# A change to a kernel

A Trainium2 kernel in raw Bass. Each change is traced through the code before it is run; then its result is given, and at the end why.

## The inputs

From the reference program:

~~~python
kernel_name = 'mk_flamingo_gated_d1_seqx_r4_4848b8'
~~~

The reference program's inputs, by name, type and shape:

~~~text
x: float32 [16, 112, 512]
ctx_2048: float32 [16, 375, 512]
mask_BxS2_ik0: int32 [16, 375]
g_xattn: float32 [1]
g_ffn: float32 [1]
L0_xattn_Wq: float32 [512, 512]
L0_xattn_bq: float32 [512]
L0_xattn_Wk: float32 [512, 512]
L0_xattn_bk: float32 [512]
L0_xattn_Wv: float32 [512, 512]
L0_xattn_bv: float32 [512]
L0_xattn_Wo: float32 [512, 512]
L0_xattn_bo: float32 [512]
L0_xattn_ln_gamma: float32 [512]
L0_xattn_ln_beta: float32 [512]
L0_xattn_residual_scale: float32 []
L0_ffn_lut: float32 [16]
L0_ffn_gate_idx: int32 [1376, 512]
L0_ffn_up_idx: int32 [1376, 512]
L0_ffn_down_idx: int32 [512, 1376]
~~~

## The kernel

This version passes the check below. Parts that the changes do not touch are left out, as marked.

~~~python
from contextlib import ExitStack
import concourse.bass as bass
from concourse import mybir
B, S, T, H, NH = 16, 112, 375, 512, 16
INTER = 1376
P = 128
HD = H // NH
KT = H // P
HG = P // HD
NG = NH // HG
TT = 3
TP = T // TT
TE = T + 1
ROWS = B * S
CB = 4
NC = B // CB
CH = CB * S
GC = HG * S
JT = -(-INTER // P)
JW = [min(P, INTER - j * P) for j in range(JT)]
JCOL = [j * (2 * KT * P + H) for j in range(JT)]
WCOLS = JCOL[-1] + 2 * KT * JW[-1] + H
LATE = 2
LATE_COL = JCOL[JT - LATE]
LB = 2
LP = LATE_COL // (B * LB)
LW = LB * LP
assert LW * B == LATE_COL
LATE_PIECES = [(n, LATE_COL + n * LP, min(LP, WCOLS - LATE_COL - n * LP)) for n in range(-(-(WCOLS - LATE_COL) // LP))]
LUT = 16
NPAIR = LUT // 2
MASK_BITS = 14
EPS_LN = 1e-5
EPS_PROBS = 1e-8
SCORE_SCALE = HD ** -0.5
CLIP_HI = float(2.718281828459045 ** 50.0)
CLIP_LO = float(2.718281828459045 ** -50.0)
RES_MAX = 0.3
def flamingo_kernel(nc, ins, out_t):
    fp32, fp32r, bf16 = mybir.dt.float32, mybir.dt.float32r, mybir.dt.bfloat16
    i32, u16 = mybir.dt.int32, mybir.dt.uint16
    ALU = mybir.AluOpType
    ACT = mybir.ActivationFunctionType
    def need(engine, sem, value):
        if isinstance(value, int) and value <= 0:
            return
        assert isinstance(value, int) or value.min_val > 0
        engine.wait_ge(sem, value)
    def need_apart(engine, sem, value):
        need(engine, sem, value)
        engine.nop(nofuse=True)
    q_dram = nc.dram_tensor("q_parts", (P, 2, NG, ROWS), fp32, kind="Internal").ap()
    w_dram = nc.dram_tensor("w_parts", (P, 2, WCOLS), fp32, kind="Internal").ap()
    xn_dram = nc.dram_tensor("xn_parts", (P, 2, KT, ROWS), fp32, kind="Internal").ap()
    x1_dram = nc.dram_tensor("x1_rows_t", (P, KT, ROWS), fp32, kind="Internal").ap()
    top = ExitStack()
    with top:
        def sb(stack, name, shape, dt=fp32):
            return stack.enter_context(nc.sbuf_tensor(name, shape, dt))
        def ps(stack, name, shape, dt=fp32):
            return stack.enter_context(nc.psum_tensor(name, shape, dt))
        def sem(name):
            return top.enter_context(nc.semaphore(name))
        work = [ps(top, f"work{i}", [P, 512]) for i in range(2)]
# ... lines 65 to 67 left out
        ident = sb(top, "ident", [P, P])
        neg_half = sb(top, "neg_half", [P, CB])
        lut = sb(top, "lut", [P, LUT])
        lut_step = sb(top, "lut_step", [P, NPAIR])
        gates = sb(top, "gates", [P, 2])
        tanh_g = sb(top, "tanh_g", [P, 2])
        res = sb(top, "res", [P, 2])
        CT = KT * TE
        ROW_COLS = 2 * KT * CH
        TILE = JCOL[1]
        early = sb(top, "early", [P, max(4 * CT, ROW_COLS + 2 * TILE)], fp32r)
        ctx_t = [[early[:, (2 * s + i) * CT:(2 * s + i + 1) * CT].rearrange("p (k t) -> p k t", k=KT)
                  for i in range(2)] for s in range(2)]
        xf0 = early[:, 0:ROW_COLS]
        w_first = [early[:, ROW_COLS + a * TILE:ROW_COLS + (a + 1) * TILE] for a in range(2)]
        att = ExitStack()
        wk = [sb(att, f"wk{i}", [P, KT, H], fp32r) for i in range(2)]
        wv = [sb(att, f"wv{i}", [P, KT, H], fp32r) for i in range(2)]
        wo = [sb(att, f"wo{i}", [P, KT, H], fp32r) for i in range(2)]
        ctx_in = sb(att, "ctx_in", [P, KT, T])
        bq = sb(att, "bq", [P, KT])
        bk = sb(att, "bk", [P, KT])
        bv = sb(att, "bv", [P, NG])
        bo = sb(att, "bo", [P, H])
        gamma = sb(att, "gamma", [P, H])
        beta = sb(att, "beta", [P, H])
        mask = sb(att, "mask", [TP, TT, B], i32)
        prob_cap = sb(att, "prob_cap", [TP, TT, B])
        pre = ExitStack()
        stage = [sb(pre, f"stage{i}", [P, KT, H]) for i in range(2)]
# ... lines 98 to 113 left out
        wf_loaded = [sem(f"wf_loaded{j}") for j in range(JT - LATE)]
# ... lines 115 to 176 left out
        def lookup_hi(act, r, n, k, width):
            act.wait_ge(picked, 7 * (n + 1))
            need(act, w_stored[k], 32 * r)
            nc.scalar.activation(w_hi[k][:, 0:width], w_val[k][:, 0:width], ACT.Copy).then_inc(w_hi_done, 1)
        def lookup_lo(pool, n, k, width):
            pool.wait_ge(w_hi_done, n + 1)
            nc.gpsimd.tensor_tensor(w_lo[k][:, 0:width], w_val[k][:, 0:width], w_hi[k][:, 0:width],
                                    ALU.subtract).then_inc(w_lo_done, 1)
        def lookup_store(sp, n, k, width, col):
            sp.wait_ge(w_lo_done, n + 1)
            sp.dma_start(w_dram[:, 0, bass.ds(col, width)], w_hi[k][:, 0:width].bitcast(fp32))\
                .then_inc(w_stored[k], 16)
            sp.dma_start(w_dram[:, 1, bass.ds(col, width)], w_lo[k][:, 0:width].bitcast(fp32))\
                .then_inc(w_stored[k], 16)
        N_CONST = 11
        hs_banks = score_ps + pv_ps
        with nc.Block() as block:
            @block.sync
            def _(sp):
# ... lines 196 to 198 left out
                for tile, name in ((bq, "bq"), (bk, "bk"), (bv, "bv"), (bo, "bo"), (gamma, "gamma"), (beta, "beta"),
                                   (lut, "lut")):
                    sp.dma_start(tile[:], ins[name]).then_inc(c_const, 16)
                sp.dma_start(gates[:, 0:1], ins["g_xattn"]).then_inc(c_const, 16)
                sp.dma_start(gates[:, 1:2], ins["g_ffn"]).then_inc(c_const, 16)
                sp.dma_start(res[:, 0:1], ins["res"]).then_inc(c_const, 16)
                sp.dma_start(mask[:], ins["mask"]).then_inc(c_const, 16)
                sp.dma_start(stage[1][:], ins["wk"]).then_inc(c_w[1], 16)
                sp.wait_ge(wq_lo, 1)
                sp.dma_start(stage[0][:], ins["wv"]).then_inc(c_w[0], 16)
# ... lines 209 to 211 left out
                for c in range(NC):
                    for m in range(KT):
# ... lines 214 to 216 left out
                        if m == 2 and c == 0:
                            sp.wait_ge(w_lo_pool, 1)
                            sp.dma_start(stage[1][:], ins["wo"]).then_inc(c_w[1], 16)
                        if m == 3 and c == 0:
                            sp.wait_ge(hs_done, 2 * CB)
# ... lines 222 to 225 left out
            def _(pool):
# ... lines 227 to 232 left out
                def normalise(c):
                    pool.wait_ge(q_stats, 2 * CB * (c + 1))
                    nc.gpsimd.tensor_scalar(qvar[:], qmv[:, :, 1], EPS_LN, 1.0, ALU.add, ALU.mult).then_inc(q_pool, 1)
                    nc.gpsimd.tensor_scalar(qneg[:], qmv[:, :, 0], -1.0, 0.0, ALU.mult, ALU.add).then_inc(q_pool, 1)
                    pool.wait_ge(q_pool, 2 * (c + 1))
                    nc.gpsimd.tensor_tensor(qrstd[:], qvar[:], neg_half[0:S, :], ALU.pow).then_inc(q_rstd, 1)
                    pool.wait_ge(q_rstd, c + 1)
                    need(pool, hs_tr, KT * c)
                    for i in range(CB):
                        nc.gpsimd.tensor_scalar(hs[:, i, :], xq[c % 2][:, i, :], qneg[:, i:i + 1], qrstd[:, i:i + 1],
                                                ALU.add, ALU.mult).then_inc(hs_done, 1)
                def split_lo(i, dst):
                    pool.wait_ge(wsplit_hi, i + 1)
                    nc.gpsimd.tensor_tensor(dst[1][:], stage[i % 2][:], dst[0][:], ALU.subtract).then_inc(w_lo_pool, 1)
# ... lines 247 to 258 left out
                def split_hi(i, dst):
                    act.wait_ge(c_w[i % 2], 16 * (i // 2 + 1))
                    nc.scalar.activation(dst[0][:], stage[i % 2][:], ACT.Copy).then_inc(wsplit_hi, 1)
                def hs_high(c):
                    for k in range(KT):
                        act.wait_ge(hs_tr, KT * c + k + 1)
                        if k == 0:
                            need(act, q_mm, KT * (c - 1))
                        nc.scalar.activation(hs_t[c % 2][0][:, k, :], hs_banks[k][:, 0:CH], ACT.Copy).then_inc(hs_hi, 1)
# ... lines 268 to 287 left out
            def _(dve):
# ... lines 289 to 296 left out
                def hs_low(c):
                    for k in range(KT):
                        dve.wait_ge(hs_hi, KT * c + k + 1)
                        nc.vector.tensor_tensor(hs_t[c % 2][1][:, k, :], hs_banks[k][:, 0:CH], hs_t[c % 2][0][:, k, :],
                                                ALU.subtract).then_inc(hs_lo, 1)
# ... lines 302 to 323 left out
                for c in range(NC):
                    for m in range(KT):
# ... lines 326 to 328 left out
                        nc.vector.scalar_tensor_tensor(q_out[:, m % 2, 1, :], work[m % 2][:, 0:CH], bq[:, m:m + 1],
                                                       q_out[:, m % 2, 0, :], ALU.add, ALU.subtract).then_inc(q_lo, 1)
                        if m == 2 and c + 2 < NC:
                            stats(c + 2)
                dve.wait_ge(bo_mm, 1)
                nc.vector.tensor_tensor(bo[0:S, :], work[0][0:S, :], bo[0:S, :], ALU.add).then_inc(cap_done, 1)
            @block.tensor
            def _(pe):
# ... lines 337 to 381 left out
        att_p = [sb(att, f"att_p{i}", [P, NG, S], fp32r) for i in range(2)]
        xr = [sb(att, f"xr{s}", [S, H]) for s in range(2)]
        xb = sb(att, "xb", [S, H])
        delta = sb(att, "delta", [S, H])
# ... lines 386 to 399 left out
        v_copied = sem("v_copied")
# ... lines 401 to 408 left out
        o_mm = sem("o_mm")
        ln_dve = sem("ln_dve")
# ... lines 411 to 415 left out
        x1_tr = sem("x1_tr")
        x1_copied = sem("x1_copied")
        rows_stored = sem("rows_stored")
        inverted = sem("inverted")
        def by_pair(half, row, u):
            return pv_ps[half][row:row + HD, 0:4 * S].rearrange("p (g u s) -> p g u s", g=2, u=2)[:, :, u, :]
        LN = 7
        LNP = 7
        def live(b):
            return not isinstance(b, int) or 0 <= b < B
        def all_iterations(engine, iteration):
            for b in range(-1, 3):
                iteration(b, b % 2)
            with engine.Fori(3, B - 4, 2) as i:
                iteration(i, 1)
                iteration(i + 1, 0)
            for b in range(B - 3, B + 2):
                iteration(b, b % 2)
        with nc.Block() as block:
            @block.tensor
            def _(pe):
                def parts(out, left, right, n_of):
                    todo = [(a, b, k) for a, b in ((0, 0), (0, 1), (1, 0)) for k in range(KT)]
                    for n, (a, b, k) in enumerate(todo):
                        mm = nc.tensor.matmul(out, left(a, k), right(b, k), start=(n == 0), stop=(n == len(todo) - 1))
                        if n == len(todo) // 2 - 1:
                            yield mm
                    mm.then_inc(n_of, 1)
                    yield mm
                def k_unit(n, s, m):
                    if m == 0:
# ... lines 447 to 451 left out
                        else:
                            pe.wait_ge(ln_dve, LN * (n - 3) + 1)
                    elif m == 1:
                        need(pe, v_copied, TT * n)
                    else:
                        pe.wait_ge(k_lo, NG * n + m - 1)
                    bank = work[(m + 1) % 2]
                    return parts(bank[:, 0:TE], lambda a, k: wk[a][:, k, m * P:(m + 1) * P],
                                 lambda b, k: ctx_t[s][b][:, k, :], k_mm)
                def v_unit(n, s, t):
                    if t == 0:
                        pe.wait_ge(k_lo, NG * n + 4)
                    else:
                        pe.wait_ge(v_copied, TT * n + t)
                    return parts(work[0][0:TP, :], lambda a, k: ctx_t[s][a][:, k, t * TP:(t + 1) * TP],
                                 lambda b, k: wv[b][:, k, :], v_mm)
                def out_proj(b):
                    pe.wait_ge(att_lo, b + 1)
                    if isinstance(b, int) and b == 0:
                        pe.wait_ge(k_lo, NG * 2 + 3)
                    else:
                        pe.wait_ge(x1_copied, b)
                    for _ in parts(work[1][0:S, :], lambda a, k: att_p[a][:, k, :], lambda c, k: wo[c][:, k, :], o_mm):
                        pass
                def transposed(src, done):
                    for k in range(KT):
                        mm = nc.tensor.transpose(work[1][:, k * S:(k + 1) * S], src[:, k * P:(k + 1) * P],
                                                 ident[0:S, 0:S])
                    mm.then_inc(done, 1)
                def transpose_xn(b):
                    pe.wait_ge(ln_dve, LN * (b + 1))
                    if live(b + 3):
                        pe.wait_ge(k_lo, NG * (b + 3) + 3)
                    transposed(xn, xn_tr)
                def transpose_x1(b):
                    pe.wait_ge(xn_lo, b + 1)
                    transposed(x1, x1_tr)
                def scores(b, s, g, t):
                    i = TT * g + t
                    if i == 0:
                        pe.wait_ge(q_loaded, 64 * (b + 1))
                    if t == 0:
                        pe.wait_ge(k_lo, NG * b + g + 1)
                    need(pe, exp_done, TT * NG * b + i - 1)
                    for n, (a, c) in enumerate(((0, 0), (0, 1), (1, 0))):
                        mm = nc.tensor.matmul(score_ps[i % 2][0:TP, 0:GC], k_t[s][a][:, g, t * TP:(t + 1) * TP],
                                              q_blk[:, c, g, :], start=(n == 0), stop=(n == 2))
                    mm.then_inc(scores_done, 1)
                def pv(b, s, g):
                    pe.wait_ge(clip_done, TT * (NG * b + g + 1))
                    if g == 0:
                        pe.wait_ge(v_copied, TT * (b + 1))
                    if g % 2 == 0:
                        need(pe, divided, 4 * (2 * b + g // 2 - 1))
                    for u in range(2):
                        for t in range(TT):
                            for odd in range(2):
                                j = 2 * u + odd
                                h = HG * g + j
                                col = ((g % 2) * 2 + u) * S
                                mm = nc.tensor.matmul(pv_ps[g // 2][64 * odd:64 * odd + 64, col:col + S],
                                                      val[s][:, t, h // 2, odd:odd + 2, :],
                                                      prob[g % 2][:, t, j * S:(j + 1) * S],
                                                      start=(t == 0), stop=(t == TT - 1))
                    mm.then_inc(pv_done, 1)
                def iteration(b, s):
                    def project():
                        for m in range(NG):
                            yield from k_unit(b + 1, 1 - s, m)
                        for t in range(TT):
                            yield from v_unit(b + 1, 1 - s, t)
                    halves = project() if live(b + 1) else None
                    def half():
                        if halves:
                            next(halves)
                    def sc(g, t):
                        if live(b):
                            scores(b, s, g, t)
                    def out(g):
                        if live(b):
                            pv(b, s, g)
                    sc(0, 0); half(); sc(0, 1); half(); sc(0, 2)
                    sc(1, 0); half(); sc(1, 1); half(); sc(1, 2)
                    out(0); half()
                    sc(2, 0); half(); sc(2, 1); half(); sc(2, 2)
                    out(1); half()
                    if live(b - 2):
                        transpose_xn(b - 2)
                    sc(3, 0); half(); sc(3, 1); half(); sc(3, 2)
                    out(2)
                    if live(b - 2):
                        transpose_x1(b - 2)
                    half()
                    if live(b - 1):
                        out_proj(b - 1)
                    half()
                    out(3); half(); half()
                all_iterations(pe, iteration)
            @block.scalar
            def _(act):
                def split_ctx(n, s):
                    act.wait_ge(ctx_loaded, 16 * (n + 1))
                    need(act, v_mm, TT * (n - 1))
                    nc.scalar.activation(ctx_t[s][0][:, :, 0:T], ctx_in[:], ACT.Copy).then_inc(ctx_hi, 1)
                def key_hi(n, s, m):
                    act.wait_ge(k_mm, NG * n + m + 1)
                    if m == 0:
                        need(act, scores_done, TT * NG * (n - 1))
                    nc.scalar.activation(k_t[s][0][:, m, :], work[(m + 1) % 2][:, 0:TE], ACT.Identity,
                                         bias=bk[:, m:m + 1]).then_inc(k_hi, 1)
                def value(n, s, t):
                    act.wait_ge(v_mm, TT * n + t + 1)
                    if t == 0:
                        need(act, pv_done, NG * (n - 1))
                        if isinstance(n, int) and n < 2:
                            act.wait_ge(zeroed, 6)
                    nc.scalar.activation(val[s][:, t, :, 0:3:2, :], work[0][0:TP, :].rearrange(
                        "p (h o d) -> p h o d", o=2, d=HD), ACT.Copy).then_inc(v_copied, 1)
                def exp(b, g, t):
                    i = TT * g + t
                    act.wait_ge(scores_done, TT * NG * b + i + 1)
                    if t == 0:
                        need(act, pv_done, NG * b + g - 1)
                    nc.scalar.activation(prob[g % 2][:, t, :], score_ps[i % 2][0:TP, 0:GC], ACT.Exp,
                                         scale=SCORE_SCALE).then_inc(exp_done, 1)
                def sums(b, half):
                    act.wait_ge(pv_done, NG * b + 2 * half + 2)
                    need(act, divided, 4 * (2 * b + half - 1))
                    for odd in range(2):
                        for u in range(2):
                            q = HD * (2 * odd + u)
                            nc.scalar.activation(den[half][q:q + HD, :, :], by_pair(half, 32 + 32 * odd, u), ACT.Copy,
                                                 scale=1.0 + EPS_PROBS).then_inc(den_done, 1)
                def att_high(b):
                    act.wait_ge(divided, 8 * (b + 1))
                    need(act, o_mm, b)
                    nc.scalar.activation(att_p[0][:], att_t[:], ACT.Copy).then_inc(att_hi, 1)
                def xn_high(b):
                    act.wait_ge(xn_tr, b + 1)
                    need(act, rows_stored, 32 * b)
                    nc.scalar.activation(xn_p[:, 0, :, :], work[1][:, 0:KT * S].rearrange("p (k s) -> p k s", k=KT),
                                         ACT.Copy).then_inc(xn_hi, 1)
                def x1_copy(b):
                    act.wait_ge(x1_tr, b + 1)
                    nc.scalar.activation(x1_t[:], work[1][:, 0:KT * S].rearrange("p (k s) -> p k s", k=KT),
                                         ACT.Copy).then_inc(x1_copied, 1)
                def iteration(b, s):
                    steps = iter([(b, LB * b + k, k, LP, j) for k in range(LB) for j in range(NPAIR)])
                    def ex(g, t):
                        if live(b):
                            exp(b, g, t)
                    def look():
                        if live(b):
                            lookup_pair(act, *next(steps))
                    def kh(m):
                        if live(b + 1):
                            key_hi(b + 1, 1 - s, m)
                    def va(t):
                        if live(b + 1):
                            value(b + 1, 1 - s, t)
                    ex(0, 0); look(); ex(0, 1)
                    if live(b - 1):
                        lookup_hi(act, b - 1, LB * (b - 1) + 1, 1, LP)
                    kh(0); look(); ex(0, 2)
                    if live(b - 1):
                        sums(b - 1, 1)
                    look()
                    ex(1, 0); look(); ex(1, 1); look(); kh(1); ex(1, 2); look()
                    if live(b - 1):
                        att_high(b - 1)
                    if live(b + 2):
                        split_ctx(b + 2, s)
                    ex(2, 0); look(); kh(2); ex(2, 1); look(); ex(2, 2); look()
                    kh(3)
                    ex(3, 0)
                    if live(b):
                        sums(b, 0)
                    if live(b - 2):
                        xn_high(b - 2)
                    look(); ex(3, 1); look(); va(0); ex(3, 2); look(); look()
                    if live(b - 2):
                        x1_copy(b - 2)
                    look(); va(1)
                    if live(b):
                        lookup_hi(act, b, LB * b, 0, LP)
                    look(); look(); va(2)
                all_iterations(act, iteration)
            @block.vector
            def _(dve):
# ... lines 641 to 643 left out
                def clip(b, g, t):
                    dve.wait_ge(exp_done, TT * (NG * b + g) + t + 1)
                    p_ = prob[g % 2][:, t, :]
                    nc.vector.tensor_scalar(p_, p_, CLIP_LO, prob_cap[:, t, bass.ds(b, 1)], ALU.max, ALU.min)\
                        .then_inc(clip_done, 1)
                def key_lo(n, s, m):
                    dve.wait_ge(k_hi, NG * n + m + 1)
                    nc.vector.scalar_tensor_tensor(k_t[s][1][:, m, :], work[(m + 1) % 2][:, 0:TE],
                                                   bk[:, m:m + 1], k_t[s][0][:, m, :], ALU.add, ALU.subtract)\
                        .then_inc(k_lo, 1)
                def divide(b, half):
                    dve.wait_ge(den_done, 4 * (2 * b + half + 1))
                    nc.vector.reciprocal(den[half][:], den[half][:]).then_inc(inverted, 1)
                    dve.wait_ge(inverted, 2 * b + half + 1)
                    need(dve, att_lo, b)
                    for odd in range(2):
                        for u in range(2):
                            q = HD * (2 * odd + u)
                            nc.vector.tensor_tensor(att_t[q:q + HD, 2 * half:2 * half + 2, :],
                                                    by_pair(half, 96 * odd, u), den[half][q:q + HD, :, :],
                                                    ALU.mult).then_inc(divided, 1)
                def ln(b, k):
                    done = LN * b
                    if k == 0:
                        dve.wait_ge(o_mm, b + 1)
                        need(dve, ln_pool, LNP * (b - 1) + 5)
                        nc.vector.tensor_tensor(delta[:], work[1][0:S, :], bo[0:S, :], ALU.add).then_inc(ln_dve, 1)
                    elif k == 1:
                        need_apart(dve, ln_dve, done + 1)
                        nc.vector.bn_stats(stats_b[:, 0, :], delta[:]).then_inc(ln_dve, 1)
                    elif k == 2:
                        need_apart(dve, ln_dve, done + 2)
                        nc.vector.bn_aggr(mv[:, 0, :], stats_b[:, 0, :]).then_inc(ln_dve, 1)
                    elif k == 3:
                        dve.wait_ge(ln_pool, LNP * b + 3)
                        nc.vector.tensor_scalar(delta[:], delta[:], mv[:, 0, 0:1], rs_b[:, 2:3], ALU.subtract, ALU.mult)\
                            .then_inc(ln_dve, 1)
                    elif k == 4:
                        need_apart(dve, ln_pool, LNP * b + 5)
                        nc.vector.bn_stats(stats_b[:, 1, :], x1[:]).then_inc(ln_dve, 1)
                    elif k == 5:
                        need_apart(dve, ln_dve, done + 5)
                        nc.vector.bn_aggr(mv[:, 1, :], stats_b[:, 1, :]).then_inc(ln_dve, 1)
                    else:
                        dve.wait_ge(ln_pool, LNP * b + 7)
                        need(dve, xn_tr, b)
                        nc.vector.tensor_scalar(xn[:], x1[:], mv[:, 1, 0:1], rs_b[:, 4:5], ALU.subtract, ALU.mult)\
                            .then_inc(ln_dve, 1)
                def xn_low(b):
                    dve.wait_ge(xn_hi, b + 1)
                    nc.vector.tensor_tensor(xn_p[:, 1, :, :], work[1][:, 0:KT * S].rearrange("p (k s) -> p k s", k=KT),
                                            xn_p[:, 0, :, :], ALU.subtract).then_inc(xn_lo, 1)
                def iteration(b, s):
                    steps = iter([(b, LB * b + k, k, LP, j) for k in range(LB) for j in range(1, NPAIR)])
                    def cl(g, t):
                        if live(b):
                            clip(b, g, t)
                    def kl(m):
                        if live(b + 1):
                            key_lo(b + 1, 1 - s, m)
                    def look():
                        if live(b):
                            lookup_pick(dve, *next(steps))
                    def lns(b, *ks):
                        if live(b):
                            for k in ks:
                                ln(b, k)
                    cl(0, 0); lns(b - 2, 3); cl(0, 1); kl(0); cl(0, 2); look()
                    if live(b - 1):
                        divide(b - 1, 1)
                    cl(1, 0); cl(1, 1); look(); kl(1); look(); cl(1, 2); look(); lns(b - 2, 4, 5)
                    cl(2, 0); look(); kl(2); cl(2, 1); look(); lns(b - 2, 6); cl(2, 2); look(); kl(3)
                    cl(3, 0)
                    if live(b):
                        divide(b, 0)
                    look()
                    if live(b - 2):
                        xn_low(b - 2)
                    cl(3, 1); look(); cl(3, 2); look(); look()
                    lns(b - 1, 0); look(); lns(b - 1, 1); look(); lns(b - 1, 2); look()
                    if live(b + 1):
                        next_masks(b + 1)
                def next_masks(b):
                    dve.wait_ge(idx_loaded, 16 * (b + 1))
                    lookup_masks(dve, b, LB * b, LW)
                all_iterations(dve, iteration)
            @block.gpsimd
            def _(pool):
                def split_ctx(n, s):
                    pool.wait_ge(ctx_hi, n + 1)
                    nc.gpsimd.tensor_tensor(ctx_t[s][1][:, :, 0:T], ctx_in[:], ctx_t[s][0][:, :, 0:T], ALU.subtract)\
                        .then_inc(ctx_lo, 1)
                def add_beta(b, s):
                    pool.wait_ge(x_loaded[s], 16 * ((b + 2 - s) // 2) if isinstance(b, int) else 8 * (b + 2 - s))
                    need(pool, ln_pool, LNP * (b - 1) + 5)
                    nc.gpsimd.tensor_tensor(xb[:], xr[s][:], beta[0:S, :], ALU.add).then_inc(xb_done, 1)
                def att_low(b):
                    pool.wait_ge(att_hi, b + 1)
                    nc.gpsimd.tensor_tensor(att_p[1][:], att_t[:], att_p[0][:], ALU.subtract).then_inc(att_lo, 1)
                def ln(b, k):
                    done = LNP * b
# ... lines 745 to 755 left out
                    elif k == 3:
                        pool.wait_ge(ln_dve, LN * b + 4)
                        nc.gpsimd.tensor_tensor(delta[:], delta[:], gamma[0:S, :], ALU.mult).then_inc(ln_pool, 1)
                    elif k == 4:
                        pool.wait_ge(ln_pool, done + 4)
                        pool.wait_ge(xb_done, b + 1)
                        need(pool, x1_tr, b)
                        nc.gpsimd.tensor_tensor(x1[:], delta[:], xb[:], ALU.add).then_inc(ln_pool, 1)
                    elif k == 5:
                        need_apart(pool, ln_dve, LN * b + 6)
# ... lines 766 to 771 left out
                def iteration(b, s):
                    def lns(b, *ks):
                        if live(b):
                            for k in ks:
                                ln(b, k)
                    if live(b - 1):
                        lookup_lo(pool, LB * (b - 1) + 1, 1, LP)
                    lns(b - 2, 3, 4)
                    if live(b - 1):
                        att_low(b - 1)
                        add_beta(b - 1, 1 - s)
                    lns(b - 2, 5, 6)
                    if live(b + 2):
                        split_ctx(b + 2, s)
                    if live(b):
                        lookup_lo(pool, LB * b, 0, LP)
                    lns(b - 1, 0, 1, 2)
                all_iterations(pool, iteration)
            @block.sync
            def _(sp):
                def load_ctx(n):
                    need(sp, ctx_lo, n)
                    sp.dma_start(ctx_in[:], ins["ctx"][n]).then_inc(ctx_loaded, 16)
                def load_q(b):
                    need(sp, scores_done, TT * NG * b)
                    for j in range(HG):
                        sp.dma_start(q_blk[j * HD:(j + 1) * HD, :, :, j * S:(j + 1) * S].bitcast(fp32),
                                     q_dram[j * HD:(j + 1) * HD, :, :, bass.ds(b * S, S)]).then_inc(q_loaded, 16)
                def load_x(b, s):
                    need(sp, xb_done, b - 1)
                    sp.dma_start(xr[s][:], ins["x"][bass.ds(b * S, S), :]).then_inc(x_loaded[s], 16)
                def load_idx(b):
                    sp.wait_ge(bits_done, 2 * (b))
                    sp.dma_start(idx[:], ins["idx"][:, bass.ds(b * LW, LW)]).then_inc(idx_loaded, 16)
                def store_rows(b):
                    sp.wait_ge(xn_lo, b + 1)
                    sp.dma_start(xn_dram[:, :, :, bass.ds(b * S, S)].rearrange("p a k s -> p (a k) s"),
                                 xn_p[:].rearrange("p a k s -> p (a k) s").bitcast(fp32)).then_inc(rows_stored, 16)
                    sp.wait_ge(x1_copied, b + 1)
                    sp.dma_start(x1_dram[:, :, bass.ds(b * S, S)], x1_t[:]).then_inc(rows_stored, 16)
                def iteration(b, s):
                    if live(b + 3):
                        load_ctx(b + 3)
                    if live(b - 1):
                        lookup_store(sp, LB * (b - 1) + 1, 1, LP, (b - 1) * LW + LP)
                    if live(b + 1) and live(b):
                        load_idx(b + 1)
                        load_q(b + 1)
                        load_x(b + 1, 1 - s)
                    if isinstance(b, int) and b == B - 1:
                        sp.wait_ge(v_mm, TT * B)
                        sp.wait_ge(rows_stored, 32 * (B - 4))
                        sp.dma_start(xf0.rearrange("p (a s) -> p a s", s=CH).bitcast(fp32),
                                     xn_dram[:, :, :, 0:CH].rearrange("p a k s -> p (a k) s")).then_inc(xf_loaded[0], 16)
                        for k in range(LB):
                            sp.wait_ge(w_stored[k], 32 * (B - 2))
                        for a in range(2):
                            sp.dma_start(w_first[a].bitcast(fp32), w_dram[:, a, 0:TILE]).then_inc(wf_loaded[0], 16)
                    if live(b - 2):
                        store_rows(b - 2)
                    if live(b):
                        lookup_store(sp, LB * b, 0, LP, b * LW)
                load_ctx(1)
                sp.wait_ge(zeroed, 7)
                load_q(0)
                load_idx(0)
                load_x(0, 0)
                all_iterations(sp, iteration)
                for k in range(LB):
                    sp.wait_ge(w_stored[k], 32 * (B))
                sp.wait_ge(rows_stored, 32 * B)
        att.close()
        ffn = ExitStack()
        wf = [sb(ffn, f"wf{i}", [P, WCOLS - TILE], fp32r) for i in range(2)]
        xf = [xf0.rearrange("p (a k s) -> p a k s", a=2, k=KT), sb(ffn, "xf1", [P, 2, KT, CH], fp32r)[:]]
        x1f = sb(ffn, "x1f", [P, 2, KT, CH])
        idx2 = x1f[:].rearrange("p a k s -> p (a k s)")[:, 0:WCOLS - LATE_COL].bitcast(i32)
        silu = [sb(ffn, f"silu{s}", [P, CH]) for s in range(2)]
        hid = [sb(ffn, f"hid{s}", [P, CH]) for s in range(2)]
        hid_p = [[sb(ffn, f"hid_p{s}{i}", [P, CH], fp32r) for i in range(2)] for s in range(2)]
        bit0_2 = sb(ffn, "bit0_2", [P, LP], u16)
        pair_id2 = sb(ffn, "pair_id2", [P, LP], u16)
        pair_mask2 = sb(ffn, "pair_mask2", [P, NPAIR - 1, LP], u16)
        pair_val = [sb(ffn, f"pair_val{i}", [P, LP]) for i in range(2)]
        w_val2 = sb(ffn, "w_val2", [P, LP])
        x1f_loaded = [sem(f"x1f_loaded{s}") for s in range(2)]
        gate_mm = sem("gate_mm")
# ... lines 859 to 868 left out
        hid_hi = sem("hid_hi")
        hid_lo = sem("hid_lo")
        down_mm = sem("down_mm")
        down_all = sem("down_all")
        y_done = sem("y_done")
        y_stored = [sem(f"y_stored{s}") for s in range(2)]
        gate_ps, up_ps = work, score_ps
        acc = pv_ps + pair_ps
        PARTS = ((0, 0), (0, 1), (1, 0))
        LATE_RATE = 4
        FREE = 2
        def wf_cols(a, at, end):
            return w_first[a][:, at:end] if end <= TILE else wf[a][:, at - TILE:end - TILE]
        def gate_w(a, j, k):
            return wf_cols(a, JCOL[j] + k * JW[j], JCOL[j] + (k + 1) * JW[j])
        def up_w(a, j, k):
            return wf_cols(a, JCOL[j] + (KT + k) * JW[j], JCOL[j] + (KT + k + 1) * JW[j])
        def down_w(a, j, m):
            at = JCOL[j] + 2 * KT * JW[j] + m * P
            return wf_cols(a, at, at + P)[0:JW[j], :]
        with nc.Block() as block:
            @block.sync
            def _(sp):
                def load_xn(c, s):
                    sp.dma_start(xf[s].rearrange("p a k s -> p (a k) s").bitcast(fp32),
                                 xn_dram[:, :, :, bass.ds(c * CH, CH)].rearrange("p a k s -> p (a k) s"))\
                        .then_inc(xf_loaded[s], 16)
                def load_x1(c, s):
                    sp.dma_start(x1f[:, s, :, :], x1_dram[:, :, bass.ds(c * CH, CH)]).then_inc(x1f_loaded[s], 16)
                for j in range(1, JT - LATE):
                    for a in range(2):
                        sp.dma_start(wf_cols(a, JCOL[j], JCOL[j + 1]).bitcast(fp32), w_dram[:, a, JCOL[j]:JCOL[j + 1]])\
                            .then_inc(wf_loaded[j], 16)
                    if j == 1:
                        sp.dma_start(idx2, ins["idx"][:, LATE_COL:WCOLS]).then_inc(late_idx, 16)
                load_xn(1, 1)
                sp.wait_ge(late_bits, 2 * len(LATE_PIECES))
                load_x1(0, 0)
                load_x1(1, 1)
                for c in range(NC):
                    s = c % 2
                    sp.wait_ge(y_done, KT * (c + 2))
                    sp.dma_start(out_t[:, :, c * CH:(c + 1) * CH].rearrange("k p s -> p k s"), x1f[:, s, :, :])\
# ... lines 912 to 919 left out
            def _(pe):
                def up_units(c, s, j):
# ... lines 922 to 924 left out
                    if j < JT - LATE:
                        pe.wait_ge(wf_loaded[j], 32)
                    else:
                        end = JCOL[j + 1] if j + 1 < JT else WCOLS
                        pe.wait_ge(late_lo, -(-(end - LATE_COL) // LP))
                    for name, bank, wts, n_of, free, at in (
                            ("gate", gate_ps, gate_w, gate_mm, silu_done, JT * c + j - (j > 0) + FREE),
                            ("up", up_ps, up_w, up_mm, hid_done, JT * c + j - (j > 0) + FREE)):
                        pe.wait_ge(free, at)
                        for n, (a, b) in enumerate(PARTS):
                            for k in range(KT):
# ... lines 936 to 938 left out
                def down_units(c, s, j):
                    w = JW[j]
                    pe.wait_ge(hid_lo, JT * c + j + 1 + FREE)
                    if j == 0:
                        pe.wait_ge(y_done, KT * (c + 1))
# ... lines 944 to 950 left out
                def chunk(c, s):
                    for j in range(JT):
                        up_units(c, s, j)
                        if j > 0:
                            down_units(c, s, j - 1)
                    down_units(c, s, JT - 1)
# ... lines 957 to 961 left out
            def _(act):
                def silu_of(c, j):
                    w = JW[j]
                    act.wait_ge(gate_mm, JT * c + j + 1)
                    act.wait_ge(hid_done, JT * c + j - (j > 0) + FREE)
                    nc.scalar.activation(silu[j % 2][0:w, :], gate_ps[j % 2][0:w, 0:CH], ACT.Silu).then_inc(silu_done, 1)
                def high_of(c, j):
                    w = JW[j]
                    act.wait_ge(hid_done, JT * c + j + 1 + FREE)
                    act.wait_ge(down_mm, JT * c + j - (j > 0) + FREE)
                    nc.scalar.activation(hid_p[j % 2][0][0:w, :], hid[j % 2][0:w, :], ACT.Copy).then_inc(hid_hi, 1)
                def late_steps():
                    for n, col, width in LATE_PIECES:
                        for j in range(NPAIR):
                            if j == 0:
                                act.wait_ge(late_bits, 2 * n + 1)
                                need(act, late_lo, n)
                                out = w_val2
                            else:
                                need(act, late_picked, 7 * n + j - 2 - (j == 1))
                                out = pair_val[j % 2]
                            nc.scalar.activation(out[:, 0:width], bit0_2[:, 0:width], ACT.Identity,
                                                 scale=lut_step[:, j:j + 1], bias=lut[:, 2 * j:2 * j + 1])\
                                .then_inc(late_pair, 1)
                            yield
                        act.wait_ge(late_picked, 7 * (n + 1))
                        nc.scalar.activation(wf_cols(0, col, col + width), w_val2[:, 0:width], ACT.Copy).then_inc(late_hi, 1)
                        yield
                act.sem_inc(silu_done, FREE)
                late = late_steps()
                for j in range(JT):
                    for _ in range(LATE_RATE):
                        next(late, None)
                    silu_of(0, j)
                    for _ in range(LATE_RATE):
                        next(late, None)
                    high_of(0, j)
                with act.Fori(1, NC, 1) as c:
                    for j in range(JT):
                        silu_of(c, j)
                        high_of(c, j)
            @block.vector
            def _(dve):
                def late_steps():
                    for n, col, width in LATE_PIECES:
                        dve.wait_ge(late_idx, 16)
                        need(dve, late_pair, NPAIR * n)
                        at = col - LATE_COL
                        low = idx2.bitcast(u16)[:, 2 * at:2 * (at + width):2]
                        nc.vector.tensor_scalar(bit0_2[:, 0:width], low, 1, None, ALU.bitwise_and).then_inc(late_bits, 1)
                        nc.vector.tensor_scalar(pair_id2[:, 0:width], low, MASK_BITS, None, ALU.bitwise_and)\
                            .then_inc(late_bits, 1)
                        yield
                        dve.wait_ge(late_bits, 2 * n + 2)
                        for j in range(1, NPAIR):
                            nc.vector.tensor_scalar(pair_mask2[:, j - 1, 0:width], pair_id2[:, 0:width], float(2 * j),
                                                    None, ALU.is_equal).then_inc(late_masks, 1)
                        yield
                        dve.wait_ge(late_masks, 7 * (n + 1))
                        for j in range(1, NPAIR):
                            if j > 1:
                                dve.wait_ge(late_picked, 7 * n + j - 1)
                            dve.wait_ge(late_pair, NPAIR * n + j + 1)
                            nc.vector.copy_predicated(w_val2[:, 0:width], pair_mask2[:, j - 1, 0:width],
                                                      pair_val[j % 2][:, 0:width]).then_inc(late_picked, 1)
                            yield
                def hidden(c, j):
                    w = JW[j]
                    dve.wait_ge(silu_done, JT * c + j + 1 + FREE)
                    dve.wait_ge(up_mm, JT * c + j + 1)
                    dve.wait_ge(hid_lo, JT * c + j - (j > 0) + FREE)
                    nc.vector.tensor_tensor(hid[j % 2][0:w, :], silu[j % 2][0:w, :], up_ps[j % 2][0:w, 0:CH],
                                            ALU.mult).then_inc(hid_done, 1)
                def hidden_low(c, j):
                    w = JW[j]
                    dve.wait_ge(hid_hi, JT * c + j + 1)
                    nc.vector.tensor_tensor(hid_p[j % 2][1][0:w, :], hid[j % 2][0:w, :], hid_p[j % 2][0][0:w, :],
                                            ALU.subtract).then_inc(hid_lo, 1)
                def output(c, s):
                    dve.wait_ge(down_mm, JT * (c + 1) + FREE)
                    for m in range(KT):
                        nc.vector.scalar_tensor_tensor(x1f[:, s, m, :], acc[m][:, 0:CH], tanh_g[:, 1:2],
                                                       x1f[:, s, m, :], ALU.mult, ALU.add).then_inc(y_done, 1)
                dve.sem_inc(hid_done, FREE)
                dve.sem_inc(hid_lo, FREE)
                dve.sem_inc(y_done, KT)
                late = late_steps()
                for j in range(JT):
                    for _ in range(LATE_RATE):
                        next(late, None)
                    hidden(0, j)
                    for _ in range(LATE_RATE):
                        next(late, None)
                    hidden_low(0, j)
                output(0, 0)
                with dve.Fori(1, NC, 1) as c:
                    for j in range(JT):
                        hidden(c, j)
                        hidden_low(c, j)
                    output(c, c % 2)
            @block.gpsimd
            def _(pool):
                for n, col, width in LATE_PIECES:
                    pool.wait_ge(late_hi, n + 1)
                    nc.gpsimd.tensor_tensor(wf_cols(1, col, col + width), w_val2[:, 0:width],
                                            wf_cols(0, col, col + width), ALU.subtract).then_inc(late_lo, 1)
        ffn.close()
def kernel(**inputs):
# ... lines 1070 to 1076 left out
    def rows(v):
        return np.ascontiguousarray(np.broadcast_to(v.reshape(1, -1), (P, v.size)))
    def feature_major(w):
        return np.ascontiguousarray(w.T.reshape(KT, P, -1).transpose(1, 0, 2))
    def columns(v):
        return np.ascontiguousarray(v.reshape(KT, P).T)
# ... lines 1083 to 1113 left out
    ins = {n: nc.dram_tensor(f"in_{n}", v.shape, mb.dt.from_np(v.dtype), kind="ExternalInput").ap()
           for n, v in arrays.items()}
    out_t = nc.dram_tensor("out_t", (KT, P, ROWS), mb.dt.float32, kind="ExternalOutput").ap()
# ... lines 1117 to 1121 left out
~~~

## The check

Each version is built for the chip and then run in the instruction-level simulator with its race detector on. The run must end, and the outputs must be finite and agree with the reference within bounds. A version can fail by a data race, a semaphore race, a deadlock, NaN or inf, wrong values, a read of memory that it has not written, or a refusal by the build. The simulator fills memory that was never written with NaN and refuses most reads of bytes that still belong to an earlier tile.

## Change 1, to the kernel above

~~~diff
--- before.py
+++ after.py
@@ -80,8 +80,9 @@
                   for i in range(2)] for s in range(2)]
         xf0 = early[:, 0:ROW_COLS]
         w_first = [early[:, ROW_COLS + a * TILE:ROW_COLS + (a + 1) * TILE] for a in range(2)]
+        wk = [sb(top, f"wk{i}", [P, KT, H], fp32r) for i in range(2)]
+        w_second = [wk[a][:].rearrange("p k h -> p (k h)")[:, 0:TILE] for a in range(2)]
         att = ExitStack()
-        wk = [sb(att, f"wk{i}", [P, KT, H], fp32r) for i in range(2)]
         wv = [sb(att, f"wv{i}", [P, KT, H], fp32r) for i in range(2)]
         wo = [sb(att, f"wo{i}", [P, KT, H], fp32r) for i in range(2)]
         ctx_in = sb(att, "ctx_in", [P, KT, T])
@@ -423,6 +424,10 @@
         LNP = 7
         def live(b):
             return not isinstance(b, int) or 0 <= b < B
+        def is_last(b):
+            return isinstance(b, int) and b == B - 1
+        def out_bank(b):
+            return work[0] if is_last(b) else work[1]
         def all_iterations(engine, iteration):
             for b in range(-1, 3):
                 iteration(b, b % 2)
@@ -467,11 +472,13 @@
                                  lambda b, k: wv[b][:, k, :], v_mm)
                 def out_proj(b):
                     pe.wait_ge(att_lo, b + 1)
-                    if isinstance(b, int) and b == 0:
+                    if is_last(b):
+                        pe.wait_ge(v_copied, TT * B)
+                    elif isinstance(b, int) and b == 0:
                         pe.wait_ge(k_lo, NG * 2 + 3)
                     else:
                         pe.wait_ge(x1_copied, b)
-                    for _ in parts(work[1][0:S, :], lambda a, k: att_p[a][:, k, :], lambda c, k: wo[c][:, k, :], o_mm):
+                    for _ in parts(out_bank(b)[0:S, :], lambda a, k: att_p[a][:, k, :], lambda c, k: wo[c][:, k, :], o_mm):
                         pass
                 def transposed(src, done):
                     for k in range(KT):
@@ -530,6 +537,8 @@
                     def out(g):
                         if live(b):
                             pv(b, s, g)
+                    if is_last(b - 1):
+                        out_proj(b - 1)
                     sc(0, 0); half(); sc(0, 1); half(); sc(0, 2)
                     sc(1, 0); half(); sc(1, 1); half(); sc(1, 2)
                     out(0); half()
@@ -542,7 +551,7 @@
                     if live(b - 2):
                         transpose_x1(b - 2)
                     half()
-                    if live(b - 1):
+                    if live(b - 1) and not is_last(b - 1):
                         out_proj(b - 1)
                     half()
                     out(3); half(); half()
@@ -610,10 +619,12 @@
                         if live(b + 1):
                             value(b + 1, 1 - s, t)
                     ex(0, 0); look(); ex(0, 1)
+                    if is_last(b - 1):
+                        sums(b - 1, 1)
                     if live(b - 1):
                         lookup_hi(act, b - 1, LB * (b - 1) + 1, 1, LP)
                     kh(0); look(); ex(0, 2)
-                    if live(b - 1):
+                    if live(b - 1) and not is_last(b - 1):
                         sums(b - 1, 1)
                     look()
                     ex(1, 0); look(); ex(1, 1); look(); kh(1); ex(1, 2); look()
@@ -624,9 +635,11 @@
                     ex(2, 0); look(); kh(2); ex(2, 1); look(); ex(2, 2); look()
                     kh(3)
                     ex(3, 0)
+                    if is_last(b):
+                        xn_high(b - 2)
                     if live(b):
                         sums(b, 0)
-                    if live(b - 2):
+                    if live(b - 2) and not is_last(b):
                         xn_high(b - 2)
                     look(); ex(3, 1); look(); va(0); ex(3, 2); look(); look()
                     if live(b - 2):
@@ -667,7 +680,7 @@
                     if k == 0:
                         dve.wait_ge(o_mm, b + 1)
                         need(dve, ln_pool, LNP * (b - 1) + 5)
-                        nc.vector.tensor_tensor(delta[:], work[1][0:S, :], bo[0:S, :], ALU.add).then_inc(ln_dve, 1)
+                        nc.vector.tensor_tensor(delta[:], out_bank(b)[0:S, :], bo[0:S, :], ALU.add).then_inc(ln_dve, 1)
                     elif k == 1:
                         need_apart(dve, ln_dve, done + 1)
                         nc.vector.bn_stats(stats_b[:, 0, :], delta[:]).then_inc(ln_dve, 1)
@@ -714,10 +727,12 @@
                     cl(1, 0); cl(1, 1); look(); kl(1); look(); cl(1, 2); look(); lns(b - 2, 4, 5)
                     cl(2, 0); look(); kl(2); cl(2, 1); look(); lns(b - 2, 6); cl(2, 2); look(); kl(3)
                     cl(3, 0)
+                    if is_last(b):
+                        xn_low(b - 2)
                     if live(b):
                         divide(b, 0)
                     look()
-                    if live(b - 2):
+                    if live(b - 2) and not is_last(b):
                         xn_low(b - 2)
                     cl(3, 1); look(); cl(3, 2); look(); look()
                     lns(b - 1, 0); look(); lns(b - 1, 1); look(); lns(b - 1, 2); look()
@@ -818,15 +833,17 @@
                         load_idx(b + 1)
                         load_q(b + 1)
                         load_x(b + 1, 1 - s)
-                    if isinstance(b, int) and b == B - 1:
+                    if is_last(b):
                         sp.wait_ge(v_mm, TT * B)
                         sp.wait_ge(rows_stored, 32 * (B - 4))
                         sp.dma_start(xf0.rearrange("p (a s) -> p a s", s=CH).bitcast(fp32),
                                      xn_dram[:, :, :, 0:CH].rearrange("p a k s -> p (a k) s")).then_inc(xf_loaded[0], 16)
                         for k in range(LB):
                             sp.wait_ge(w_stored[k], 32 * (B - 2))
-                        for a in range(2):
-                            sp.dma_start(w_first[a].bitcast(fp32), w_dram[:, a, 0:TILE]).then_inc(wf_loaded[0], 16)
+                        for j, tile in enumerate((w_first, w_second)):
+                            for a in range(2):
+                                sp.dma_start(tile[a].bitcast(fp32), w_dram[:, a, j * TILE:(j + 1) * TILE])\
+                                    .then_inc(wf_loaded[j], 16)
                     if live(b - 2):
                         store_rows(b - 2)
                     if live(b):
@@ -842,7 +859,7 @@
                 sp.wait_ge(rows_stored, 32 * B)
         att.close()
         ffn = ExitStack()
-        wf = [sb(ffn, f"wf{i}", [P, WCOLS - TILE], fp32r) for i in range(2)]
+        wf = [sb(ffn, f"wf{i}", [P, WCOLS - 2 * TILE], fp32r) for i in range(2)]
         xf = [xf0.rearrange("p (a k s) -> p a k s", a=2, k=KT), sb(ffn, "xf1", [P, 2, KT, CH], fp32r)[:]]
         x1f = sb(ffn, "x1f", [P, 2, KT, CH])
         idx2 = x1f[:].rearrange("p a k s -> p (a k s)")[:, 0:WCOLS - LATE_COL].bitcast(i32)
@@ -875,10 +892,12 @@
         gate_ps, up_ps = work, score_ps
         acc = pv_ps + pair_ps
         PARTS = ((0, 0), (0, 1), (1, 0))
-        LATE_RATE = 4
+        LATE_RATE = 3, 4
         FREE = 2
         def wf_cols(a, at, end):
-            return w_first[a][:, at:end] if end <= TILE else wf[a][:, at - TILE:end - TILE]
+            if end <= 2 * TILE:
+                return (w_first, w_second)[at // TILE][a][:, at % TILE:(end - 1) % TILE + 1]
+            return wf[a][:, at - 2 * TILE:end - 2 * TILE]
         def gate_w(a, j, k):
             return wf_cols(a, JCOL[j] + k * JW[j], JCOL[j] + (k + 1) * JW[j])
         def up_w(a, j, k):
@@ -895,11 +914,11 @@
                         .then_inc(xf_loaded[s], 16)
                 def load_x1(c, s):
                     sp.dma_start(x1f[:, s, :, :], x1_dram[:, :, bass.ds(c * CH, CH)]).then_inc(x1f_loaded[s], 16)
-                for j in range(1, JT - LATE):
+                for j in range(2, JT - LATE):
                     for a in range(2):
                         sp.dma_start(wf_cols(a, JCOL[j], JCOL[j + 1]).bitcast(fp32), w_dram[:, a, JCOL[j]:JCOL[j + 1]])\
                             .then_inc(wf_loaded[j], 16)
-                    if j == 1:
+                    if j == 2:
                         sp.dma_start(idx2, ins["idx"][:, LATE_COL:WCOLS]).then_inc(late_idx, 16)
                 load_xn(1, 1)
                 sp.wait_ge(late_bits, 2 * len(LATE_PIECES))
@@ -990,10 +1009,10 @@
                 act.sem_inc(silu_done, FREE)
                 late = late_steps()
                 for j in range(JT):
-                    for _ in range(LATE_RATE):
+                    for _ in range(LATE_RATE[0]):
                         next(late, None)
                     silu_of(0, j)
-                    for _ in range(LATE_RATE):
+                    for _ in range(LATE_RATE[1]):
                         next(late, None)
                     high_of(0, j)
                 with act.Fori(1, NC, 1) as c:
@@ -1047,10 +1066,10 @@
                 dve.sem_inc(y_done, KT)
                 late = late_steps()
                 for j in range(JT):
-                    for _ in range(LATE_RATE):
+                    for _ in range(LATE_RATE[0]):
                         next(late, None)
                     hidden(0, j)
-                    for _ in range(LATE_RATE):
+                    for _ in range(LATE_RATE[1]):
                         next(late, None)
                     hidden_low(0, j)
                 output(0, 0)
~~~

### Trace

1. The diff, in order.
- `wk` moves from stack `att` to `top`; `w_second[a]` views its first TILE = 1536 columns.
- `is_last(b)` (15) and `out_bank` put the output projection of batch 15 in `work[0]`.
- PE: `out_proj(15)` waits `v_copied` 48 in place of `x1_copied` 15, and is issued at the start of iteration 16.
- ACT: `sums(15, 1)` is earlier in iteration 16; `xn_high(13)` is earlier in iteration 15.
- DVE: `ln(b, 0)` reads `out_bank(b)`; `xn_low(13)` precedes `divide(15, 0)`.
- SP: iteration 15 also loads `w_second`, on `wf_loaded[1]`.
- FFN: `wf` shrinks by TILE, `wf_cols` has three regions, the loads start at j=2, and `LATE_RATE` becomes 3, 4.

2. Space. In the attention phase the same tiles are live. In the FFN phase `wk` adds 2·2048·4 = 16384 bytes and `wf` loses 2·1536·4 = 12288, so growth is 4096 bytes. The printed FFN tiles: wf 108544, xf1 14336, x1f 14336, silu 3584, hid 3584, hid_p 7168, bit0_2 864, pair_id2 864, masks 6048, pair_val 3456, w_val2 1728, together 164512. The printed top tiles: early 6656·4 = 26624, wk 16384, small ones about 648, together 43656. The total is 208168 against about 212,800 usable (the Trainium skill's SBUF page gives about 208 KiB after the descriptor scratch). It fits with about 4,600 bytes on what is printed; hidden top tiles, if any, cannot be added.

3. Does loading `w_second` overwrite keys' weights still in use? `sp.wait_ge(v_mm, TT * B)` asks for 48. `k_unit(15, 0..3)` is issued before `v_unit(15, *)`, and the Trainium skill's TensorE page says MATMULs complete in program order. So every `wk` read is over. Columns 1536..3071 of `w_dram` come from batches 0..3, since LW = 864. The wait is 448 per slot, and `lookup_hi` for round r waits for 32·r, so rounds complete one after the other. Batches 0..13 are in DRAM. This load is ordered.

4. FFN indexing. Tile 1 gate k=0: at=1536, end=1664 gives `w_second[:, 0:128]`. Its last down piece: at=2944, end=3072 gives 1408:1536. Tile 2 starts at wf column 0. WCOLS = 16640 ends at 13568, the width of `wf`. `wf_loaded[1]` receives two increments of 16, matching the wait for 32. `idx2` is loaded at j=2, reached since JT-LATE = 9.

5. Late rate. WCOLS-LATE_COL = 2816, LP = 432, so 7 pieces of 9 yields: 63 steps on both ACT and DVE. Seven steps per j finish all 63 after j=8, before tile 9 needs `late_lo` 4. Both engines keep the same grouping. Within a piece, ACT step 9 needs DVE step 9, which needs ACT step 8. No cycle arises across the `silu_of`/`hidden` boundaries.

6. Does the early `out_proj(15)` deadlock? It waits `att_lo` 16. Before `att_low(15)` Pool runs `lookup_lo` for batch 15, then `lns(14, 3, 4)`; DVE supplies `ln(14, 3)` at the start of iteration 16, and `x1_tr` 14 was raised in iteration 15. Then DVE `divide(15, 1)` needs `den_done`, from ACT `sums(15, 1)`, which needs `pv_done` 64 and `divided` 120, both from iteration 15. ACT `att_high(15)` follows `lookup_hi`, whose picks were issued in iteration 15. None of this needs `out_proj(15)`. In iteration 15, `xn_high(13)` needs `xn_tr` 14, which PE raises before scores group 3. The order can proceed.

7. The new target `work[0]`. Its last writers are K units m=1, 3 and the V units of batch 15. `v_unit(15, 0)` waited `k_lo` 64, so DVE has read the K results; `v_copied` 48 covers the ACT reads. DVE's `ln(15, 0)` waits `o_mm` 16 and reads `work[0]`. The new bank is cleanly handed over.

8. The removed wait is `x1_copied` 15 ahead of `out_proj(15)`. What else relied on it? On `work[1]`, iteration 16 on PE is: `out_proj(15)` (now `work[0]`), `transpose_xn(14)`, `transpose_x1(14)`. ACT then runs `x1_copy(14)`, reading `work[1]` and raising `x1_copied` to 15. In iteration 17 PE's next writer of `work[1]` is `transpose_xn(15)`, whose only wait is `pe.wait_ge(ln_dve, LN * (b + 1))`, i.e. 112; `live(18)` is false. Does 112 imply that `x1_copy(14)` has completed?

9. Backwards from `ln_dve` 112. It is raised by DVE `ln(15, 6)`, which waits `ln_pool` 112 and `xn_tr` 15. `xn_tr` 15 is `transpose_xn(14)`, before the copy. The Pool side contains `ln(15, 4)`, with `need(pool, x1_tr, b)` = 15: this proves only that the transposes into `work[1]` ended, which is the event that starts the copy as well. `ln(15, 0)` waits `o_mm` 16, from `out_proj(15)`, which no longer waits for the copy. The remaining ACT inputs in iteration 16 are `lookup_hi(15)`, `att_high(15)` and `xn_high(14)`, all issued on ACT before `x1_copy(14)`.

10. Could another path close it? SP `store_rows(14)` waits `x1_copied` 15 and raises `rows_stored`, but that returns only to ACT `xn_high(15)`, which itself waits `xn_tr` 16, after `transpose_xn(15)`. `x1_copied` otherwise appears only in `out_proj`. Pool lines 745–755 and 766–771 are partly unseen; the printed uses there wait on `ln_dve`, `ln_pool`, `xb_done` and `x1_tr`. For a middle batch, say b=7, `out_proj(7)` waits `x1_copied` 7, so `o_mm` and hence `ln_dve` 56 cover `x1_copy(6)`. Batch 15 alone loses that chain.

11. The pair is ACT reading `work[1]` columns 0..447 in `x1_copy(14)` against PE writing the same columns in `transpose_xn(15)`. In time the LN chain probably takes longer than the copy, but no semaphore orders them. The Trainium skill's PSUM page asks for guarding by bank and quadrant, and treats a TensorE write beside a ScalarE read there as a collision. So values may well come out right while the ordering is missing.

12. Weighing: weight reuse, bank `work[0]`, indexing, progress and space hold on the printed lines, with space tight. The one open fault is the lost order on `work[1]` between batch 14's copy and batch 15's transpose, which a race detector working on semaphore order should report in attention's tail. The forecast is a data race; the residual doubt is an ordering in the unseen Pool lines.

Verdict before the run: it fails with a data race (chance of passing: 22 in 100).

### Result

The version failed with a data race.

~~~text
PsumBankConflict: PSUM bank conflict (core 0): PE WRITE(work1) and the earlier Activation READ(work1) both use PSUM bank 1, partitions 0-31, and nothing orders them: the earlier instruction is Activation instruction #820 and engine PE is only synchronized with Activation instructions through #819.
Prior Instruction I-3718 : ACT Activation wait:S[x1_tr]>=15 out=[dt.float32@x1_t_set:[[448, 128], [1, 448]]] in=[dt.float32@work1_set:[[512, 128], [1, 448]], 0, 1, 0] func=ActivationFunctionType.Copy  update:S[x1_copied]++1
Current Instruction I-2650 :  PE Matmult wait:S[ln_dve]>=112 out=[dt.float32@work1_set:[[512, 128], [1, 112]]] in=[dt.float32@ident_set:[[128, 112], [1, 112]], dt.float32@xn_set:[[512, 112], [1, 128]]] start_tensor_calc=True stop_tensor_calc=True is_transpose=True tile_size=(128, 128) tile_position=(0, 0) 
~~~

## Trying a fix

Steps 8 to 11 found this fault: Activation instruction #820, waiting for x1_tr 15, is x1_copy(14) reading work1, and the Matmult waiting for ln_dve 112 is transpose_xn(15). PE is synchronized only through #819, so that transpose must wait for x1_copied 15.

~~~diff
--- before.py
+++ after.py
@@ -488,4 +488,6 @@
                 def transpose_xn(b):
                     pe.wait_ge(ln_dve, LN * (b + 1))
+                    if is_last(b):
+                        pe.wait_ge(x1_copied, b)
                     if live(b + 3):
                         pe.wait_ge(k_lo, NG * (b + 3) + 3)
~~~

The wait puts x1_copy(14) before the first write of transpose_xn(15), while out_proj(15) stays early in work[0]. It cannot close a cycle: ACT issues that copy in iteration 16, needing only transpose_x1(14). Increment 16 of x1_copied follows x1_tr 16, hence follows the new wait. Space is unchanged. The remaining risk is a fault in the FFN phase, which the stopped run had not reached; its printed counts and indexing hold. Chance of passing: 90 in 100.

The patched version passed the check.

The run confirms that waiting for `x1_copied` 15 removes the conflict; the patched version was not run on a chip. The patch cures the fault and keeps the early `out_proj(15)`, giving up only an overlap of `transpose_xn(15)` with `x1_copy(14)`. The forecast's "needing only transpose_x1(14)" is false: ACT issues `sums(15, 1)`, the `lookup_hi` of batch 15, `att_high(15)` and `xn_high(14)` first. None needs `transpose_xn(15)`, so no cycle arises.

## Why change 1 failed

The deciding rule, from the message and the Trainium skill's PSUM page, is that accesses by two engines to one bank and quadrant need an order. That page says the hardware does not arbitrate and that a collision returns wrong data. Whether a chip would meet it is unclear: after the transposes end, the rival write still passes through Pool and DVE steps, so an overlap looks unlikely (not run).

Before the change, `out_proj(15)` itself waited for the copy, and its `o_mm` carried that order on to `ln_dve`.

The trace in hindsight. The forecast was right, by the real cause. Steps 8 and 9 decided it.

Step 3 is false in "Columns 1536..3071 of `w_dram` come from batches 0..3": with LW = 864, batch 0 ends at column 863 and batch 1 at 1727, so those columns come from batches 1 to 3. The conclusion there stands. Step 9's list of the remaining ACT inputs of iteration 16 leaves out `sums(15, 1)`, which feeds `divide(15, 1)`; it too is issued before `x1_copy(14)`, so the walk's conclusion is unchanged.

The message settles step 10's doubt about the unseen Pool lines: they add no order. The pass of the patched version bears out step 2's conclusion that the tiles fit, hidden ones included, and the progress argued in step 6.

To carry over. When a change moves one user of a PSUM bank elsewhere and drops its wait, find the next access left in the old bank and check that its own waits still imply the completion of the other engine's earlier access, not merely the event that started it.
